# A change to a kernel

A Trainium2 kernel in raw Bass. Each change is traced through the code before it is run; then its result is given, and at the end why.

## The inputs

From the reference program:

~~~python
kernel_name = 'mk_recurrent_d1_jaxref_r8_36e326'
~~~

The reference program's inputs, by name, type and shape:

~~~text
L0_attn_x: float32 [16, 256, 128]
L0_attn_W_in: float32 [3, 128, 128]
L0_attn_b_in: float32 [3, 128]
L0_attn_params_log: float32 [3, 128]
L0_attn_W_mid: float32 [2, 128, 128]
L0_attn_b_mid: float32 [2, 128]
L0_attn_w1_w: float32 [128, 128]
L0_attn_w1_b: float32 [128]
L0_attn_w2_w: float32 [128, 128]
L0_attn_w2_b: float32 [128]
L0_attn_ln_g: float32 [128]
L0_attn_ln_b: float32 [128]
L0_ffn_W1: float32 [8, 128, 512]
L0_ffn_W2: float32 [8, 512, 128]
L0_ffn_Wg: float32 [128, 8]
L0_ffn_bg: float32 [8]
~~~

## The kernel

This version passes the check below. Parts that the changes do not touch are left out, as marked.

~~~python
from contextlib import ExitStack
import concourse.bass as bass
from concourse import mybir
P = 128
F32 = mybir.dt.float32
F32R = mybir.dt.float32r
BF16 = mybir.dt.bfloat16
I32 = mybir.dt.int32
ALU = mybir.AluOpType
ACT = mybir.ActivationFunctionType
AX_X = mybir.AxisListType.X
CH = 4
EPS = 1e-5
TWO_PI = 6.283185307179586
TWO_PI_HI = 6.28125
TWO_PI_LO = TWO_PI - TWO_PI_HI
def lru_moe(nc, x, W_small, columns, rows, W1, W2, Wg, bg, out):
    B, T, D = x.shape
    _, E, H = W1.shape
    NB = B * T // (P * CH)
    NT = NB * CH
    K = T // CH
    HALF = NB // 2
    BPH = B // 2
    COLS = BPH * K
    HC = H // P
    NTILE = NT + E - 1
    NTOK = B * T
    RW = D + 4
    RING = 4
    NBLK = 2 * CH
    EARLY = 6
    HEAD = 10
    ROUNDS = (NTILE - 2 - HEAD) // RING
    NWORD = -(-NTILE // RING)
    WCH = H
    NWCH = E * H // WCH
    UP_DMA = 4
    ACT_J = CH - 1
    WARM = 8
    XB = 4
    PAIRS = NB // 2
    assert EARLY > CH and EARLY % 4 == 2 and D == P and K * 2 == P and H == 512 and E == 8 and NB == 8 and HEAD % RING == 2
    xs_dram = nc.dram_tensor("sorted_rows", (NTILE * P, RW), F32, kind="Internal").ap()
    gate_dram = nc.dram_tensor("gate_rows", (NTOK + RING * P, D), F32, kind="Internal").ap()
    ctx = ExitStack()
    with ctx:
        def sb(name, shape, dt=F32):
            return ctx.enter_context(nc.sbuf_tensor(name, shape, dt))
        def sem(name):
            return ctx.enter_context(nc.semaphore(name))
        bank = [ctx.enter_context(nc.psum_tensor(f"bank{i}", [P, 512], F32)) for i in range(8)]
        x_sb = sb("x_sb", [P, NB, CH, D])
        xn = sb("xn", [P, NT, RW])
        x_h = sb("x_h", [P, CH, NB * P], F32R)
# ... lines 56 to 66 left out
        w1b_c, w2b_c = cols_sb[:, 8:9], cols_sb[:, 9:10]
        g_row = sb("g_row", [P, D])
        b_row = sb("b_row", [P, D])
        bg_row = sb("bg_row", [P, E])
        ident = sb("ident", [P, P])
        tri = sb("tri", [P, P], BF16)
        ones_b = sb("ones_b", [P, P], BF16)
        neg_half = sb("neg_half", [P, HALF])
        eps_c = sb("eps_c", [P, 1])
        e_minus = sb("e_minus", [P, E])
        tile_at = sb("tile_at", [P, NTILE])
        pexp = sb("pexp", [P, 3])
        mag = sb("mag", [P, 2])
        ang = sb("ang", [P, 6])
        angi = sb("angi", [P, 1], I32)
        pw = sb("pw", [P, 3, 2, CH + 1])
# ... lines 83 to 104 left out
        fmv = sb("fmv", [P, NT, 2])
        fveps = sb("fveps", [P, NT])
        fnmean = sb("fnmean", [P, NT])
        frstd = sb("frstd", [P, NT])
        fnmr = sb("fnmr", [P, NT])
# ... lines 110 to 119 left out
        token = sb("token", [P, NTILE], I32)
        rot = sb("rot", [P, 4, COLS])
        ra, rb, rc, rd = rot[:, 0, :], rot[:, 1, :], rot[:, 2, :], rot[:, 3, :]
        tabt = rot[:, 0, 0:4 * (K // 2 + 1)].rearrange("p (a b k) -> p a b k", a=2, b=2)
        ones_f = rot[:, 3, 0:E * (NT + 1)]
        carry = sb("carry", [P, 2, NB * P])
        s_sb = sb("s_sb", [P, NB, CH, D])
        fill = sb("fill", [P, RING, RW])
        v_h = sb("v_h", [P, CH, 2, D], F32R)
        v_l = sb("v_l", [P, CH, 2, D], F32R)
        xs_in = sb("xs_in", [P, RING, RW])
        xs_h = sb("xs_h", [P, 2, P], F32R)
        xs_l = sb("xs_l", [P, 2, P], F32R)
        ht = sb("ht", [P, 2, H])
        th = sb("th", [P, 2, D])
        gate = sb("gate", [P, RING, D])
        blk = sb("blk", [P, 8, COLS])
        outT, g1, yT = blk[:, 0:4, :], blk[:, 4:6, :], blk[:, 6:8, :]
        hid = blk[:, EARLY % 4:EARLY % 4 + 2, :]
        early = blk[:, :, :].rearrange("p a b -> p (a b)")
        def part(at, *shape):
            n = 1
            for d in shape:
                n *= d
            names = " ".join("abc"[:len(shape)])
            return early[:, at:at + n].rearrange(f"p ({names}) -> p {names}", **dict(zip("abc", shape)))
        tv = part(0, CH - 1, 2, D)
        tvp = part(768, CH - 1, 2, D)
        wtmp = part(1536, 2, CH, D)
        lg = part(2816, NT, E)
        posm = part(2816, E, NT)
        cand = part(3072, NT, E)
        aug = part(3328, E, NT + 1)
        base = part(3592, E, NT + 1)
        onehot = early[:, 3856:3856 + E * NT // 2].bitcast(BF16).rearrange("p (e n) -> p e n", e=E)
        tcmp = part(768, NTILE, E - 1)
        m_0 = part(0, D)[:, :]
        x_in = [sem(f"x_in{i}") for i in range(NB)]
        par_in = sem("par_in")
        win_in = sem("win_in")
        wmid_in = sem("wmid_in")
        row_in = sem("row_in")
# ... lines 162 to 167 left out
        dve_step = sem("dve_step")
        act_step = sem("act_step")
        fill_ready = sem("fill_ready")
        eps_ready = sem("eps_ready")
        filled = sem("filled")
        wgH_ready = sem("wgH_ready")
        wgL_ready = sem("wgL_ready")
# ... lines 175 to 188 left out
        bc_ready = sem("bc_ready")
# ... lines 190 to 206 left out
        tex_ready = sem("tex_ready")
# ... lines 208 to 217 left out
        ytok_ready = sem("ytok_ready")
        fstat_ready = sem("fstat_ready")
        frstd_ready = sem("frstd_ready")
        row_ready = sem("row_ready")
        sorted_out = sem("sorted_out")
# ... lines 223 to 226 left out
        up_done = sem("up_done")
        hid_ready = sem("hid_ready")
        hT_done = sem("hT_done")
        ht_ready = sem("ht_ready")
        down_done = sem("down_done")
        th_ready = sem("th_ready")
        gate_ready = sem("gate_ready")
        gate_out = [sem(f"gate_out{i}") for i in range(RING)]
        gate_ld = [sem(f"gate_ld{i}") for i in range(NB)]
        early_ready = sem("early_ready")
        sn_ready = sem("sn_ready")
        half0_ready = sem("half0_ready")
        half1_ready = sem("half1_ready")
        stored = sem("stored")
        ps_wT = bank[4]
        ps_vT = [bank[4], bank[6]]
        ps_x = [bank[0], bank[1], bank[7], bank[5]]
        ps_lg = bank[2]
        ps_rt = bank[3]
        ps_v = [[bank[4], bank[5]], [bank[6], bank[7]]]
        ps_m, ps_mb = bank[0], bank[1]
        ps_o = [bank[0], bank[1]]
        ps_1 = [bank[2], bank[3]]
        ps_2 = [bank[6], bank[7]]
        ps_y = [bank[4], bank[5]]
        ps_xs = [bank[0], bank[2]]
        ps_up = [bank[1], bank[3]]
        ps_hT = [bank[6], bank[7]]
        ps_dn = [bank[4], bank[5]]
        x_dram = x.rearrange("b t d -> (b t) d").rearrange("(g p j) d -> g p j d", p=P, j=CH)
        out_dram = out.rearrange("b t d -> (b t) d").rearrange("(g p j) d -> g p j d", p=P, j=CH)
        gate_v = gate_dram[0:NTOK, :].rearrange("(g p j) d -> g p j d", p=P, j=CH)
        gate_in = xn[:, :, 0:D].rearrange("p (g j) d -> p g j d", j=CH)
        up_dram, down_dram = W1.rearrange("d e h -> d (e h)"), W2.rearrange("p e c d -> p (e c d)")
        def bk(ap):
            return ap.rearrange("p (b k) -> p b k", k=K)
        def over_b(tab):
            return tab.unsqueeze(1).broadcast_to([P, BPH, K])
        def s_blk(b):
            hf, j = divmod(b, CH)
            return s_sb[:, hf * HALF:(hf + 1) * HALF, j, :]
        def q3(ap):
            return ap.rearrange("p (q d) -> p q d", d=D)
        block = ctx.enter_context(nc.Block())
        @block.sync
        def _(sp):
            for bb in range(NB):
                sp.dma_start(x_sb[:, bb, :, :], x_dram[bb]).then_inc(x_in[bb], 16)
                if bb == 1:
                    sp.dma_start(wg[:, :], Wg).then_inc(win_in, 16)
            sp.dma_start(w_small[:, 3:7, :], W_small[:, 3:7, :]).then_inc(wmid_in, 16)
            sp.dma_start(bg_row[:, :], bg.rearrange("(a d) -> a d", a=1).broadcast_to([P, E])).then_inc(row_in, 16)
            sp.dma_start(g_row[:, :], rows[0:1, :].broadcast_to([P, D])).then_inc(row_in, 16)
            sp.dma_start(b_row[:, :], rows[1:2, :].broadcast_to([P, D])).then_inc(row_in, 16)
            sp.wait_ge(fill_ready, 1)
            rounds = NTILE // RING
            whole = rounds * RING * P
            for u in range(RING):
                sp.dma_start(xs_dram[0:whole, :].rearrange("(i u p) c -> u p i c", u=RING, p=P)[u],
                             fill[:, u, :].unsqueeze(1).broadcast_to([P, rounds, RW])).then_inc(filled, 16)
            sp.dma_start(xs_dram[whole:NTILE * P, :].rearrange("(u p) c -> p u c", p=P),
                         fill[:, 0:NTILE - rounds * RING, :]).then_inc(filled, 16)
            for i in range(UP_DMA):
                cols = slice(i * E * H // UP_DMA, (i + 1) * E * H // UP_DMA)
                sp.dma_start(up_l[:, cols].bitcast(F32), up_dram[:, cols]).then_inc(up_in[i], 16)
            sp.dma_start(down_w[:, :], down_dram).then_inc(down_in, 16)
            sp.wait_ge(sorted_out, 16 * NT)
            def load(t, r):
                sp.dma_start(xs_in[:, r, :], xs_dram[bass.ds(t * P, P), :]).then_inc(xs_ld[r], 16)
            for t in range(RING):
                load(t, t)
            rounds = NTILE // RING - 1
            with sp.Fori(0, rounds) as i:
                for u in range(RING):
                    sp.wait_ge(xsL_ready, i * RING + u + 1)
                    load(i * RING + u + RING, u)
            for t in range((rounds + 1) * RING, NTILE):
                sp.wait_ge(xsL_ready, t - RING + 1)
                load(t, t % RING)
            for r in range(RING):
                sp.wait_ge(gate_out[r], 16 * ((NTILE - r + RING - 1) // RING))
            for bb in [*range(HALF, NB), *range(HALF)]:
                sp.dma_start(gate_in[:, bb, :, :], gate_v[bb]).then_inc(gate_ld[bb], 16)
            for bb in range(HALF):
                sp.wait_ge(half0_ready, bb + 1)
                sp.dma_start(out_dram[bb], x_sb[:, bb, :, :]).then_inc(stored, 16)
            for j in range(CH):
                sp.wait_ge(half1_ready, j + 1)
                sp.dma_start(out_dram[HALF:NB, :, j, :].rearrange("g p d -> p g d"),
                             x_sb[:, HALF:NB, j, :]).then_inc(stored, 16)
            sp.wait_ge(stored, 16 * (HALF + CH))
        @block.gpsimd
        def _(pool):
            G = nc.gpsimd
            count = [0]
            def mark(ins):
                count[0] += 1
                ins.then_inc(pool_step, 1)
            def link(ins):
                mark(ins)
                pool.wait_ge(pool_step, count[0])
            mark(G.memset(ident[:], 0.0))
            mark(G.memset(tri[:], 1.0))
            mark(G.memset(fill[:], 0.0))
            G.memset(neg_half[:], -0.5)
            mark(G.memset(pw[:, :, :, 0:1], 0.0))
            mark(G.memset(tab[:, :, 0:1], 0.0))
            G.memset(eps_c[:], EPS).then_inc(eps_ready, 1)
            for i in range(RING):
                G.memset(eights[:, i:i + 1], float(E ** i))
# ... lines 337 to 353 left out
            def normalise(bb):
                pool.wait_ge(rstd_ready, bb // 2 + 1)
                for j in range(ACT_J, CH):
                    n = bb * CH + j
                    last = G.tensor_scalar(xn[:, n, 0:D], x_sb[:, bb, j, :], mv[:, n, 0:1], rstd[:, n:n + 1],
                                           ALU.subtract, ALU.mult)
                last.then_inc(xnp_ready, 1)
# ... lines 361 to 370 left out
            def extend_pw(n):
                extend(pw, [pwt[:, i, :, 0:2 * (n + 1)].rearrange("p a (c l) -> p a c l", c=2) for i in range(2)], n)
# ... lines 373 to 409 left out
            G.tensor_tensor(bm[:], bm[:], bin_c[:, 2:3], ALU.add).then_inc(table_ready, 1)
            pool.wait_ge(filled, 16 * (RING + 1))
            pool.wait_ge(slot_ready, 1)
            for n in range(NT):
                G.indirect_dma_start(out=xs_dram, out_offset=bass.IndirectOffsetOnAxis(ap=slot[:, n:n + 1], axis=0),
                                     in_=xn[:, n, :], in_offset=None).then_inc(sorted_out, 16)
            def inverse_std(b, done):
                n = slice(b * HALF, (b + 1) * HALF)
                mark(G.tensor_scalar(fveps[:, n], fmv[:, n, 1], EPS, None, ALU.add))
                link(G.tensor_scalar(fnmean[:, n], fmv[:, n, 0], -1.0, None, ALU.mult))
                link(G.tensor_tensor(frstd[:, n], fveps[:, n], neg_half[:], ALU.pow))
                G.tensor_tensor(fnmr[:, n], fnmean[:, n], frstd[:, n], ALU.mult).then_inc(done, 1)
            def normalise_s(j):
                pool.wait_ge(frstd_ready, j + 1)
                for q in range(HALF):
                    n = j * HALF + q
                    mark(G.tensor_scalar(s_blk(j)[:, q, :], s_blk(j)[:, q, :], frstd[:, n:n + 1], fnmr[:, n:n + 1],
                                         ALU.mult, ALU.add))
            def affine(j, row, op):
                pool.wait_ge(pool_step, count[0])
                mark(G.tensor_tensor(s_blk(j), s_blk(j), row[:].unsqueeze(1).broadcast_to([P, HALF, D]), op))
            pool.wait_ge(row_ready, 2)
            for j in range(EARLY - 2):
                pool.wait_ge(fstat_ready, j + 1)
                inverse_std(j, frstd_ready)
            normalise_s(0)
            affine(0, g_row, ALU.mult)
            affine(0, b_row, ALU.add)
            for t in range(NTILE):
# ... lines 439 to 441 left out
                if t < 2:
                    pool.wait_ge(fstat_ready, EARLY - 1 + t)
                    inverse_std(EARLY - 2 + t, frstd_ready)
                j, stage_of = divmod(t + 3, 5)
                if 0 < j < EARLY:
                    if stage_of == 0:
                        normalise_s(j)
                    elif stage_of == 2:
                        affine(j, g_row, ALU.mult)
                    elif stage_of == 4 and j < EARLY - 1:
                        affine(j, b_row, ALU.add)
                    elif stage_of == 4:
                        pool.wait_ge(pool_step, count[0])
                        G.tensor_tensor(s_blk(j), s_blk(j), b_row[:].unsqueeze(1).broadcast_to([P, HALF, D]),
                                        ALU.add).then_inc(early_ready, 1)
            def combine(bb):
                pool.wait_ge(gate_ld[bb], 16)
                link(G.tensor_tensor(s_sb[:, bb, :, :], s_sb[:, bb, :, :], gate_in[:, bb, :, :], ALU.mult))
                G.tensor_tensor(x_sb[:, bb, :, :], x_sb[:, bb, :, :], s_sb[:, bb, :, :],
                                ALU.add).then_inc(half0_ready, 1)
            pool.wait_ge(pool_step, count[0])
            for bb in range(HALF):
                combine(bb)
            for k in range(EARLY, NBLK):
                pool.wait_ge(fstat_ready, k + 1)
                inverse_std(k, frstd_ready)
        @block.scalar
        def _(act):
            S = nc.scalar
            act.dma_start(cols_sb[:, :], columns).then_inc(par_in, 16)
            act.dma_start(w_small[:, 0:3, :], W_small[:, 0:3, :]).then_inc(win_in, 16)
            act.wait_ge(par_in, 16)
            S.activation(pexp[:], plog, ACT.Exp).then_inc(act_step, 1)
            act.wait_ge(act_step, 1)
            S.activation(mag[:, 0:1], pexp[:, 0:1], ACT.Exp, scale=-1.0)
            S.activation(mag[:, 1:2], pexp[:, 0:1], ACT.Exp, scale=-float(CH)).then_inc(exp_ready, 1)
            act.wait_ge(win_in, 32)
            S.copy(wg_h, wg[:]).then_inc(wgH_ready, 1)
# ... lines 480 to 483 left out
            def deviation(pair):
                act.wait_ge(stat_ready, 2 * pair + 2)
                n = slice(2 * pair * CH, 2 * (pair + 1) * CH)
                S.activation(std[:, n], mv[:, n, 1], ACT.Sqrt, bias=eps_c[:, 0:1]).then_inc(std_ready, 1)
            def normalise(bb):
                act.wait_ge(rstd_ready, bb // 2 + 1)
                for j in range(ACT_J):
                    n = bb * CH + j
                    last = S.activation(xn[:, n, 0:D], x_sb[:, bb, j, :], ACT.Identity,
                                        bias=nmr[:, n:n + 1], scale=rstd[:, n:n + 1])
                last.then_inc(xn_ready, 1)
            def upper_x(bb):
                act.wait_ge(xT_done, bb + 1)
                S.copy(x_h[:, :, bb * P:(bb + 1) * P],
                       ps_x[bb % XB][:, :].rearrange("p (j c) -> p j c", j=CH)).then_inc(xH_ready, 1)
# ... lines 499 to 511 left out
            act.wait_ge(lam_ready, 1)
            S.mul(decay[:], pw[:, 1, 1, 0:1].broadcast_to([P, COLS]), mag[:, 1:2]).then_inc(decay_ready, 1)
            act.wait_ge(row_in, 16 * 3)
            S.mul(g_row[:], g_row[:], 0.5).then_inc(row_ready, 1)
            S.mul(b_row[:], b_row[:], 0.5).then_inc(row_ready, 1)
            act.wait_ge(wmid_in, 16)
            for l in range(1, CH + 1):
# ... lines 519 to 527 left out
            S.copy(m_h[:, 1:CH, :], ps_m[:, D:CH * D]).then_inc(mH_ready, 1)
            def block_step(b, first, last):
                if b <= last:
                    act.wait_ge(o_done, b + 1)
                    if b >= 4:
                        act.wait_ge(y_ready, b - 3)
                    if b == 1:
                        act.wait_ge(tex_ready, 1)
                    S.activation(outT[:, b % 4, :], ps_o[b % 2][:, :], ACT.Identity,
                                 bias=obias[:, b % CH:b % CH + 1]).then_inc(outT_ready, 1)
                k = b - 1
                if first <= k <= last:
                    act.wait_ge(w1_done, k + 1)
                    if k >= 2:
                        act.wait_ge(w2_done, k - 1)
                    S.activation(g1[:, k % 2, :], ps_1[k % 2][:, :], ACT.Gelu,
                                 bias=w1b_c[:, 0:1]).then_inc(g1_ready, 1)
                k = b - 3
                if first <= k <= last:
                    act.wait_ge(yT_done, k + 1)
                    S.copy(s_blk(k), q3(ps_y[k % 2][:, :])).then_inc(ytok_ready, 1)
            for b in range(EARLY + 1):
                block_step(b, 0, EARLY - 1)
            def step(t, s):
                if s + 1 < NTILE:
                    act.wait_ge(xsT_done, t + 2)
                    S.copy(xs_h[:, (s + 1) % 2, :], ps_xs[(s + 1) % 2][:, 0:P]).then_inc(xsH_ready, 1)
                if s < NTILE:
                    act.wait_ge(up_done, t + 1)
                    if s >= 2:
                        act.wait_ge(hT_done, t - 1)
                    S.activation(hid[:, s % 2, :], ps_up[s % 2][:, :], ACT.Gelu_apprx_tanh).then_inc(hid_ready, 1)
                if 0 <= s - 1 < NTILE:
                    act.wait_ge(hT_done, t)
                    if s >= 3:
                        act.wait_ge(down_done, t - 2)
                    S.copy(ht[:, (s - 1) % 2, :], ps_hT[(s - 1) % 2][:, :]).then_inc(ht_ready, 1)
                if s == NTILE + 1:
                    block_step(EARLY, EARLY, NBLK - 1)
                if s >= 2:
                    act.wait_ge(down_done, t - 1)
                    S.activation(th[:, s % 2, :], ps_dn[s % 2][:, 0:D], ACT.Tanh, scale=0.5).then_inc(th_ready, 1)
            act.wait_ge(xsT_done, 1)
            S.copy(xs_h[:, 0, :], ps_xs[0][:, 0:P]).then_inc(xsH_ready, 1)
            block_step(EARLY + 1, 0, EARLY - 1)
            for t in range(HEAD):
                step(t, t)
                if t == 0:
                    block_step(EARLY + 2, 0, EARLY - 1)
            with act.Fori(0, ROUNDS) as i:
                for u in range(RING):
                    step(i * RING + HEAD + u, HEAD + u)
            for t in range(HEAD + ROUNDS * RING, NTILE + 2):
                step(t, t)
            def normalise_s(k):
                act.wait_ge(frstd_ready, k + 1)
                for q in range(HALF):
                    n = k * HALF + q
                    last = S.activation(s_blk(k)[:, q, :], s_blk(k)[:, q, :], ACT.Identity,
                                        bias=fnmr[:, n:n + 1], scale=frstd[:, n:n + 1])
                last.then_inc(sn_ready, 1)
            for b in range(EARLY + 1, NBLK + 3):
                block_step(b, EARLY, NBLK - 1)
                if EARLY <= b - 4 < NBLK - 1:
                    normalise_s(b - 4)
        @block.vector
        def _(dve):
            V = nc.vector
            count = [0]
            def mark(ins):
                count[0] += 1
                ins.then_inc(dve_step, 1)
            def settle():
                dve.wait_ge(dve_step, count[0])
            def link(ins):
                mark(ins)
                settle()
            def lower(dst, whole, upper):
                return V.tensor_tensor(dst, whole, upper.bitcast(F32), ALU.subtract)
            def stats(bb):
                dve.wait_ge(x_in[bb], 16)
                for j in range(CH):
                    mark(V.bn_stats(st[:, bb * CH + j, :], x_sb[:, bb, j, :]))
                settle()
                for j in range(CH):
                    last = V.bn_aggr(mv[:, bb * CH + j, :], st[:, bb * CH + j, :])
                last.then_inc(stat_ready, 1)
            def lower_x(bb):
                dve.wait_ge(xH_ready, bb + 1)
                lower(x_l[:, :, bb * P:(bb + 1) * P], ps_x[bb % XB][:, :].rearrange("p (j c) -> p j c", j=CH),
                      x_h[:, :, bb * P:(bb + 1) * P]).then_inc(xL_ready, 1)
            def inverse_std(pair):
                dve.wait_ge(std_ready, pair + 1)
                n = slice(2 * pair * CH, 2 * (pair + 1) * CH)
                link(V.reciprocal(rstd[:, n], std[:, n]))
                V.scalar_tensor_tensor(out=nmr[:, n], in0=mv[:, n, 0], scalar=-1.0, in1=rstd[:, n],
                                       op0=ALU.mult, op1=ALU.mult).then_inc(rstd_ready, 1)
# ... lines 625 to 676 left out
            V.tensor_tensor(onehot, pick[:].unsqueeze(1).broadcast_to([P, E, NT]),
                            e_minus[:].unsqueeze(2).broadcast_to([P, E, NT]), ALU.is_equal).then_inc(onehot_ready, 1)
            dve.wait_ge(count_done, 1)
            before = ps_rt[:, 0:E * NT].rearrange("p (e n) -> p e n", e=E)
# ... lines 681 to 692 left out
            def rotate(hf):
                vr, vi = ps_v[hf]
                br, bi = vbias[:, 0:1], vbias[:, 1:2]
                dve.wait_ge(vin_done, 2 * hf + 2)
                if hf:
                    dve.wait_ge(carry_ready, 2 * hf)
                for dst, src, b, tb in ((ra, vr, br, cosk), (rb, vi, bi, sink), (rc, vi, bi, cosk), (rd, vr, br, sink)):
                    last = V.scalar_tensor_tensor(out=bk(dst), in0=bk(src[:]), scalar=b, in1=over_b(tb),
                                                  op0=ALU.add, op1=ALU.mult)
                last.then_inc(rot_ready, 1)
            def scan(hf):
                dve.wait_ge(rot_ready, hf + 1)
                mark(V.tensor_tensor(ra, ra, rb, ALU.add))
                link(V.tensor_tensor(rc, rc, rd, ALU.subtract))
                mark(V.tensor_tensor_scan(rb, decay[:], ra, 0.0, ALU.mult, ALU.add))
                mark(V.tensor_tensor_scan(rd, decay[:], rc, 0.0, ALU.mult, ALU.add))
            def rotate_back_products(hf, c):
                tab_r, tab_i = ((cosk, sink), (sink, cosk))[c]
                settle()
                if c:
                    dve.wait_ge(carry_ready, 2 * hf + 1)
                mark(V.tensor_tensor(bk(ra), bk(rb), over_b(tab_r), ALU.mult))
                mark(V.tensor_tensor(bk(rc), bk(rd), over_b(tab_i), ALU.mult))
            def rotate_back_sum(hf, c):
                settle()
                V.tensor_tensor(bk(carry[:, c, hf * COLS:(hf + 1) * COLS])[:, :, 1:K], bk(ra)[:, :, 0:K - 1],
                                bk(rc)[:, :, 0:K - 1], (ALU.subtract, ALU.add)[c]).then_inc(carry_ready, 1)
            def rotate_back(hf, c):
                rotate_back_products(hf, c)
                rotate_back_sum(hf, c)
            dve.wait_ge(table_ready, 1)
            rotate(0)
            def carry_weights(l):
                dve.wait_ge(wtmp_ready, 1)
                V.scalar_tensor_tensor(out=b_w[:, l - 1, :], in0=wm[:, 0, :], scalar=glam[:, 1, l:l + 1],
                                       in1=wtmp[:, 0, l - 1, :], op0=ALU.mult, op1=ALU.subtract)
                V.scalar_tensor_tensor(out=c_w[:, l - 1, :], in0=wm[:, 0, :], scalar=glam[:, 0, l:l + 1],
                                       in1=wtmp[:, 1, l - 1, :], op0=ALU.mult, op1=ALU.subtract).then_inc(bc_ready, 1)
            scan(0)
            dve.wait_ge(m_done, 1)
# ... lines 733 to 745 left out
            def lower_w(c):
                cols = slice(c * WCH, (c + 1) * WCH)
                dve.wait_ge(wH_ready, c + 1)
                lower(up_l[:, cols], up_l[:, cols].bitcast(F32), up_h[:, cols]).then_inc(wL_ready, 1)
            def block_step(b, first, last):
                k = b - 2
                if first <= k <= last:
                    dve.wait_ge(w2_done, k + 1)
                    if k >= 2:
                        dve.wait_ge(yT_done, k - 1)
                    V.scalar_tensor_tensor(out=yT[:, k % 2, :], in0=ps_2[k % 2][:, :], scalar=w2b_c[:, 0:1],
                                           in1=outT[:, k % 4, :], op0=ALU.add, op1=ALU.add).then_inc(y_ready, 1)
                k = b - 3
                if first <= k <= last:
                    dve.wait_ge(ytok_ready, k + 1)
                    for q in range(HALF):
                        mark(V.bn_stats(fst[:, k * HALF + q, :], s_blk(k)[:, q, :]))
                    settle()
                    for q in range(HALF):
                        fin = V.bn_aggr(fmv[:, k * HALF + q, :], fst[:, k * HALF + q, :])
                    fin.then_inc(fstat_ready, 1)
            link(V.tensor_tensor(tcmp, tile_at[:].unsqueeze(2).broadcast_to([P, NTILE, E - 1]),
                                 base[:, 1:E, 0].unsqueeze(1).broadcast_to([P, NTILE, E - 1]), ALU.is_ge))
            dve.wait_ge(const_ready, 1)
            link(V.tensor_reduce(tex_f[:].rearrange("p m i -> p (m i)")[:, 0:NTILE], tcmp, AX_X, ALU.add))
            link(V.tensor_tensor(tex_f[:], tex_f[:], eights[:].unsqueeze(1).broadcast_to([P, NWORD + 1, RING]),
                                 ALU.mult))
            link(V.tensor_reduce(tex_r[:], tex_f[:], AX_X, ALU.add))
            V.scalar_tensor_tensor(out=tex[:], in0=tex_r[:, 1:NWORD + 1, 0], scalar=float(E ** RING),
                                   in1=tex_r[:, 0:NWORD, 0], op0=ALU.mult, op1=ALU.add).then_inc(tex_ready, 1)
            block_step(2, 0, EARLY - 1)
            rotate_back(1, 0)
            rotate_back(1, 1)
            for b in range(3, EARLY + 1):
                for c in range(4 * (b - 3), min(4 * (b - 2), NWCH)):
                    lower_w(c)
                block_step(b, 0, EARLY - 1)
            def lower_xs(t, s):
                dve.wait_ge(xsH_ready, t + 1)
                V.tensor_copy(token[:, bass.ds(t, 1)], xs_in[:, s % RING, D:D + 1].bitcast(I32))
                lower(xs_l[:, s % 2, :], ps_xs[s % 2][:, 0:P], xs_h[:, s % 2, :]).then_inc(xsL_ready, 1)
            def silu2(t, s, rnd):
                dve.wait_ge(th_ready, t + 1)
                if s >= RING:
                    dve.wait_ge(gate_out[s % RING], rnd * 16)
                V.scalar_tensor_tensor(out=gate[:, s % RING, :], in0=th[:, s % 2, :], scalar=1.0,
                                       in1=ps_dn[s % 2][:, 0:D], op0=ALU.add, op1=ALU.mult).then_inc(gate_ready, 1)
            def step(t, s, rnd):
                if s + 1 < NTILE:
                    lower_xs(t + 1, s + 1)
                if s >= 2:
                    silu2(t - 2, s - 2, rnd)
            lower_xs(0, 0)
            block_step(EARLY + 1, 0, EARLY - 1)
            for t in range(HEAD):
                step(t, t, (t - 2) // RING)
                if t == 0:
                    block_step(EARLY + 2, 0, EARLY - 1)
            with dve.Fori(0, ROUNDS) as i:
                for u in range(RING):
                    step(i * RING + HEAD + u, HEAD + u, i + (HEAD + u - 2) // RING)
            for t in range(HEAD + ROUNDS * RING, NTILE + 2):
                step(t, t, (t - 2) // RING)
            def combine(k):
                y, xk = s_blk(k), x_sb[:, HALF:NB, k - CH, :]
                mark(V.tensor_tensor(y, y, gate_in[:, HALF:NB, k - CH, :], ALU.mult))
                settle()
                V.tensor_tensor(xk, xk, y, ALU.add).then_inc(half1_ready, 1)
            def prepare(k):
                j = k - CH
                gk, xk, t = gate_in[:, HALF:NB, j, :], x_sb[:, HALF:NB, j, :], q3(rot[:, j, :])
                mark(V.tensor_tensor(t, gk, b_row[:].unsqueeze(1).broadcast_to([P, HALF, D]), ALU.mult))
                settle()
                mark(V.tensor_tensor(xk, xk, t, ALU.add))
                mark(V.tensor_tensor(gk, gk, g_row[:].unsqueeze(1).broadcast_to([P, HALF, D]), ALU.mult))
            def finish(k):
                j = k - CH
                y, xk = s_blk(k), x_sb[:, HALF:NB, j, :]
                settle()
                if k < NBLK - 1:
                    dve.wait_ge(sn_ready, k - EARLY + 1)
                    link(V.tensor_tensor(y, y, gate_in[:, HALF:NB, j, :], ALU.mult))
                    V.tensor_tensor(xk, xk, y, ALU.add).then_inc(half1_ready, 1)
                    return
                for q in range(HALF):
                    mark(V.scalar_tensor_tensor(out=y[:, q, :], in0=y[:, q, :], scalar=fmv[:, k * HALF + q, 0:1],
                                                in1=gate_in[:, HALF + q, j, :], op0=ALU.subtract, op1=ALU.mult))
                dve.wait_ge(frstd_ready, k + 1)
                settle()
                for q in range(HALF):
                    last = V.scalar_tensor_tensor(out=xk[:, q, :], in0=y[:, q, :],
                                                  scalar=frstd[:, k * HALF + q:k * HALF + q + 1],
                                                  in1=xk[:, q, :], op0=ALU.mult, op1=ALU.add)
                last.then_inc(half1_ready, 1)
            dve.wait_ge(row_ready, 2)
            block_step(EARLY + 2, EARLY, NBLK - 1)
            for bb in range(HALF, NB):
                dve.wait_ge(gate_ld[bb], 16)
            dve.wait_ge(early_ready, 1)
            for k in range(CH, EARLY):
                combine(k)
            block_step(EARLY + 3, EARLY, NBLK - 1)
            for k in range(EARLY, NBLK):
                prepare(k)
            block_step(EARLY + 4, EARLY, NBLK - 1)
            for k in range(EARLY, NBLK):
                finish(k)
        @block.tensor
        def _(pe):
            mm, tr = nc.tensor.matmul, nc.tensor.transpose
            def mm3(dst, a_h, a_l, b_h, b_l, start, stop):
                mm(dst, a_h, b_h, start=start, stop=False)
                mm(dst, a_h, b_l, start=False, stop=False)
                return mm(dst, a_l, b_h, start=False, stop=stop)
            pe.wait_ge(const_ready, 1)
            pe.wait_ge(win_in, 16 * 2)
            tr(ps_wT[:, 0:D], wi[:, 0, :], ident[:])
            tr(ps_wT[:, D:2 * D], wi[:, 1, :], ident[:]).then_inc(wT_done, 1)
            def logits(bb):
                pe.wait_ge(xL_ready, bb + 1)
                for j in range(CH):
                    n = bb * CH + j
                    tok = slice(bb * P, (bb + 1) * P)
                    dst = ps_lg[:, 2 * n * E:2 * (n + 1) * E]
                    mm(dst, x_h[:, j, tok], wg_hl[:, :], start=True, stop=False)
                    last = mm(dst[:, 0:E], x_l[:, j, tok], wg_h, start=False, stop=True)
                return last
            def busy(n):
                for _ in range(n):
                    mm(ps_rt[:, 0:P], ones_b[:], ones_b[:], start=True, stop=True)
# ... lines 876 to 896 left out
            def chunk_sums(hf, c):
                cols = slice(hf * COLS, (hf + 1) * COLS)
                for i in range(CH):
                    l = CH - 1 - i
                    last = mm3(ps_v[hf][c][:, :], v_h[:, l, c, :], v_l[:, l, c, :], x_h[:, i, cols], x_l[:, i, cols],
                               start=(i == 0), stop=(i == CH - 1))
                last.then_inc(vin_done, 1)
# ... lines 904 to 918 left out
            pe.wait_ge(mL_ready, 1)
            def block_step(b, first, last):
                if b <= last:
                    hf, j = divmod(b, CH)
                    cols = slice(hf * COLS, (hf + 1) * COLS)
                    o = ps_o[b % 2][:, :]
                    if b >= 2:
                        pe.wait_ge(outT_ready, b - 1)
                    if b == EARLY:
                        pe.wait_ge(xsL_ready, NTILE)
                    for i in range(j + 1):
                        mm3(o, m_h[:, j - i, :], m_l[:, j - i, :], x_h[:, i, cols], x_l[:, i, cols],
                            start=(i == 0), stop=False)
                    pe.wait_ge(carry_ready, 2 * hf + 2)
                    pe.wait_ge(bc_ready, j + 1)
                    mm(o, b_w[:, j, :], carry[:, 0, cols], start=False, stop=False)
                    mm(o, c_w[:, j, :], carry[:, 1, cols], start=False, stop=True).then_inc(o_done, 1)
                k = b - 1
                if first <= k <= last:
                    pe.wait_ge(outT_ready, k + 1)
                    mm(ps_1[k % 2][:, :], w1s, outT[:, k % 4, :], start=True, stop=True).then_inc(w1_done, 1)
                k = b - 2
                if first <= k <= last:
                    pe.wait_ge(g1_ready, k + 1)
                    if k == 0:
                        pe.wait_ge(rot_ready, 2)
                    if k >= 2:
                        pe.wait_ge(y_ready, k - 1)
                    mm(ps_2[k % 2][:, :], w2s, g1[:, k % 2, :], start=True, stop=True).then_inc(w2_done, 1)
                k = b - 3
                if first <= k <= last:
                    pe.wait_ge(y_ready, k + 1)
                    if k >= 2:
                        pe.wait_ge(ytok_ready, k - 1)
                    for q in range(HALF):
                        fin = tr(ps_y[k % 2][:, q * P:(q + 1) * P], yT[:, k % 2, q * P:(q + 1) * P], ident[:])
                    fin.then_inc(yT_done, 1)
            for b in range(EARLY + 1):
                block_step(b, 0, EARLY - 1)
            def transpose_x(t, s, rnd):
                r = s % RING
                pe.wait_ge(xs_ld[r], rnd * 16 + 16)
                tr(ps_xs[s % 2][:, 0:P], xs_in[:, r, 0:D], ident[:]).then_inc(xsT_done, 1)
            def experts(m):
                word = pe.value_load(tex[0:1, bass.ds(m, 1)], min_val=0, max_val=E ** 8 - 1)
                return [((word >> (3 * i)) & (E - 1)) * H for i in range(8)]
            def up(t, s, e):
                dst, a_h, a_l = ps_up[s % 2][:, :], xs_h[:, s % 2, :], xs_l[:, s % 2, :]
                pe.wait_ge(xsL_ready, t + 1)
                mm3(dst, a_h, a_l, up_h[:, bass.ds(e, H)], up_l[:, bass.ds(e, H)],
                    start=True, stop=True).then_inc(up_done, 1)
            def transpose_h(t, s):
                pe.wait_ge(hid_ready, t + 1)
                for c in range(HC):
                    last = tr(ps_hT[s % 2][:, c * P:(c + 1) * P], hid[:, s % 2, c * P:(c + 1) * P], ident[:])
                last.then_inc(hT_done, 1)
            def down(t, s, e):
                dst = ps_dn[s % 2][:, 0:D]
                pe.wait_ge(ht_ready, t + 1)
                if s >= 2:
                    pe.wait_ge(gate_ready, t - 1)
                for c in range(HC):
                    last = mm(dst, ht[:, s % 2, c * P:(c + 1) * P], down_w[:, bass.ds(e + c * D, D)],
                              start=(c == 0), stop=(c == HC - 1))
                last.then_inc(down_done, 1)
            def first_part(t, s, rnd, e):
                if s + 1 < NTILE:
                    transpose_x(t + 1, s + 1, rnd)
                if s < NTILE:
                    up(t, s, e)
                if 0 <= s - 1 < NTILE:
                    transpose_h(t - 1, s - 1)
            def steps(t0, s0, n, m, rnd_of, between=None):
                e = experts(m)
                lo = RING * ((s0 - 2) // RING) if s0 else 0
                for u in range(n):
                    s = s0 + u
                    if between:
                        between(s)
                    if s >= 2:
                        down(t0 + u - 2, s - 2, e[s - 2 - lo])
                    first_part(t0 + u + 1, s + 1, rnd_of(u), e[s + 1 - lo] if s + 1 < NTILE else None)
            def head(s):
                if s == 0:
                    block_step(EARLY + 2, 0, EARLY - 1)
                elif s == 2:
                    pe.wait_ge(down_in, 16)
                    pe.wait_ge(ytok_ready, EARLY)
            def tail(s):
                if s == NTILE + 1:
                    block_step(EARLY, EARLY, NBLK - 1)
            pe.wait_ge(outT_ready, EARLY)
            transpose_x(0, 0, 0)
            block_step(EARLY + 1, 0, EARLY - 1)
            pe.wait_ge(tex_ready, 1)
            pe.wait_ge(wL_ready, NWCH)
            pe.wait_ge(g1_ready, EARLY)
            first_part(0, 0, 0, experts(0)[0])
            steps(0, 0, 6, 0, lambda u: (u + 2) // RING, head)
            steps(6, 6, RING, 1, lambda u: (u + 8) // RING)
            with pe.Fori(0, ROUNDS) as i:
                steps(i * RING + HEAD, HEAD, RING, i + (HEAD - 2) // RING, lambda u: i + (HEAD + u + 2) // RING)
            t = HEAD + ROUNDS * RING
            steps(t, t, NTILE + 2 - t, (t - 2) // RING, lambda u: (t + u + 2) // RING, tail)
            pe.wait_ge(hid_ready, NTILE)
            pe.wait_ge(gate_ready, NTILE)
            for b in range(EARLY + 1, NBLK + 3):
                block_step(b, EARLY, NBLK - 1)
def kernel(L0_attn_x, L0_attn_W_in, L0_attn_b_in, L0_attn_params_log, L0_attn_W_mid, L0_attn_b_mid,
           L0_attn_w1_w, L0_attn_w1_b, L0_attn_w2_w, L0_attn_w2_b, L0_attn_ln_g, L0_attn_ln_b,
           L0_ffn_W1, L0_ffn_W2, L0_ffn_Wg, L0_ffn_bg):
    import numpy as np
    import concourse.bacc as bacc
    from concourse.bass_utils import run_bass_kernel_spmd
    E, H, D = L0_ffn_W2.shape
    laid_out = {
        "x": L0_attn_x,
        "w_small": np.concatenate([L0_attn_W_in, L0_attn_W_mid, L0_attn_w1_w[None], L0_attn_w2_w[None]]
                                  ).transpose(1, 0, 2),
        "columns": np.concatenate([L0_attn_params_log, L0_attn_b_in, L0_attn_b_mid, L0_attn_w1_b[None],
                                   L0_attn_w2_b[None]]).transpose(1, 0),
        "rows": np.stack([L0_attn_ln_g, L0_attn_ln_b]),
        "w1": np.asarray(L0_ffn_W1).transpose(1, 0, 2),
        "w2": np.asarray(L0_ffn_W2).reshape(E, H // P, P, D).transpose(2, 0, 1, 3),
        "wg": L0_ffn_Wg,
        "bg": L0_ffn_bg,
    }
    nc = bacc.Bacc("TRN2", target_bir_lowering=False, num_devices=1)
    arrays, args = {}, []
    for name, value in laid_out.items():
        a = np.ascontiguousarray(value)
        arrays[f"{name}_dram"] = a
        args.append(nc.dram_tensor(f"{name}_dram", a.shape, mybir.dt.from_np(a.dtype), kind="ExternalInput").ap())
    out = nc.dram_tensor("out_dram", L0_attn_x.shape, F32, kind="ExternalOutput").ap()
    lru_moe(nc, *args, out)
    r = run_bass_kernel_spmd(nc, [arrays], core_ids=[0])
    return r.results[0]["out_dram"]
~~~

## The check

Each version is built for the chip and then run in the instruction-level simulator with its race detector on. The run must end, and the outputs must be finite and agree with the reference within bounds. A version can fail by a data race, a semaphore race, a deadlock, NaN or inf, wrong values, a read of memory that it has not written, or a refusal by the build. The simulator fills memory that was never written with NaN and refuses most reads of bytes that still belong to an earlier tile.

## Change 1, to the kernel above

~~~diff
--- before.py
+++ after.py
@@ -29,7 +29,7 @@
     RW = D + 4
     RING = 4
     NBLK = 2 * CH
-    EARLY = 6
+    EARLY = NBLK - 1
     HEAD = 10
     ROUNDS = (NTILE - 2 - HEAD) // RING
     NWORD = -(-NTILE // RING)
@@ -40,7 +40,7 @@
     WARM = 8
     XB = 4
     PAIRS = NB // 2
-    assert EARLY > CH and EARLY % 4 == 2 and D == P and K * 2 == P and H == 512 and E == 8 and NB == 8 and HEAD % RING == 2
+    assert D == P and K * 2 == P and H == 512 and E == 8 and NB == 8 and HEAD % RING == 2
     xs_dram = nc.dram_tensor("sorted_rows", (NTILE * P, RW), F32, kind="Internal").ap()
     gate_dram = nc.dram_tensor("gate_rows", (NTOK + RING * P, D), F32, kind="Internal").ap()
     ctx = ExitStack()
@@ -73,6 +73,7 @@
         ones_b = sb("ones_b", [P, P], BF16)
         neg_half = sb("neg_half", [P, HALF])
         eps_c = sb("eps_c", [P, 1])
+        unread = sb("unread", [P, 1])
         e_minus = sb("e_minus", [P, E])
         tile_at = sb("tile_at", [P, NTILE])
         pexp = sb("pexp", [P, 3])
@@ -135,7 +136,7 @@
         gate = sb("gate", [P, RING, D])
         blk = sb("blk", [P, 8, COLS])
         outT, g1, yT = blk[:, 0:4, :], blk[:, 4:6, :], blk[:, 6:8, :]
-        hid = blk[:, EARLY % 4:EARLY % 4 + 2, :]
+        hid = [blk[:, (EARLY + i) % 4, :] for i in range(2)]
         early = blk[:, :, :].rearrange("p a b -> p (a b)")
         def part(at, *shape):
             n = 1
@@ -152,7 +153,7 @@
         aug = part(3328, E, NT + 1)
         base = part(3592, E, NT + 1)
         onehot = early[:, 3856:3856 + E * NT // 2].bitcast(BF16).rearrange("p (e n) -> p e n", e=E)
-        tcmp = part(768, NTILE, E - 1)
+        tcmp = fill[:, :, :].rearrange("p u c -> p (u c)")[:, 0:NTILE * (E - 1)].rearrange("p (t e) -> p t e", e=E - 1)
         m_0 = part(0, D)[:, :]
         x_in = [sem(f"x_in{i}") for i in range(NB)]
         par_in = sem("par_in")
@@ -234,7 +235,6 @@
         gate_out = [sem(f"gate_out{i}") for i in range(RING)]
         gate_ld = [sem(f"gate_ld{i}") for i in range(NB)]
         early_ready = sem("early_ready")
-        sn_ready = sem("sn_ready")
         half0_ready = sem("half0_ready")
         half1_ready = sem("half1_ready")
         stored = sem("stored")
@@ -249,10 +249,11 @@
         ps_1 = [bank[2], bank[3]]
         ps_2 = [bank[6], bank[7]]
         ps_y = [bank[4], bank[5]]
-        ps_xs = [bank[0], bank[2]]
-        ps_up = [bank[1], bank[3]]
-        ps_hT = [bank[6], bank[7]]
-        ps_dn = [bank[4], bank[5]]
+        par = EARLY % 2
+        ps_xs = [bank[par], bank[2 + par]]
+        ps_up = [bank[1 - par], bank[3 - par]]
+        ps_hT = [bank[6 + par], bank[7 - par]]
+        ps_dn = [bank[4 + par], bank[5 - par]]
         x_dram = x.rearrange("b t d -> (b t) d").rearrange("(g p j) d -> g p j d", p=P, j=CH)
         out_dram = out.rearrange("b t d -> (b t) d").rearrange("(g p j) d -> g p j d", p=P, j=CH)
         gate_v = gate_dram[0:NTOK, :].rearrange("(g p j) d -> g p j d", p=P, j=CH)
@@ -305,7 +306,7 @@
                 load(t, t % RING)
             for r in range(RING):
                 sp.wait_ge(gate_out[r], 16 * ((NTILE - r + RING - 1) // RING))
-            for bb in [*range(HALF, NB), *range(HALF)]:
+            for bb in [0, *range(HALF, NB), *range(1, HALF)]:
                 sp.dma_start(gate_in[:, bb, :, :], gate_v[bb]).then_inc(gate_ld[bb], 16)
             for bb in range(HALF):
                 sp.wait_ge(half0_ready, bb + 1)
@@ -460,11 +461,12 @@
                 G.tensor_tensor(x_sb[:, bb, :, :], x_sb[:, bb, :, :], s_sb[:, bb, :, :],
                                 ALU.add).then_inc(half0_ready, 1)
             pool.wait_ge(pool_step, count[0])
-            for bb in range(HALF):
-                combine(bb)
+            combine(0)
             for k in range(EARLY, NBLK):
                 pool.wait_ge(fstat_ready, k + 1)
                 inverse_std(k, frstd_ready)
+            for bb in range(1, HALF):
+                combine(bb)
         @block.scalar
         def _(act):
             S = nc.scalar
@@ -531,13 +533,13 @@
                     act.wait_ge(o_done, b + 1)
                     if b >= 4:
                         act.wait_ge(y_ready, b - 3)
-                    if b == 1:
-                        act.wait_ge(tex_ready, 1)
                     S.activation(outT[:, b % 4, :], ps_o[b % 2][:, :], ACT.Identity,
                                  bias=obias[:, b % CH:b % CH + 1]).then_inc(outT_ready, 1)
                 k = b - 1
                 if first <= k <= last:
                     act.wait_ge(w1_done, k + 1)
+                    if k == 0:
+                        act.wait_ge(bc_ready, CH)
                     if k >= 2:
                         act.wait_ge(w2_done, k - 1)
                     S.activation(g1[:, k % 2, :], ps_1[k % 2][:, :], ACT.Gelu,
@@ -548,6 +550,9 @@
                     S.copy(s_blk(k), q3(ps_y[k % 2][:, :])).then_inc(ytok_ready, 1)
             for b in range(EARLY + 1):
                 block_step(b, 0, EARLY - 1)
+            def load_table(func):
+                S.activation(unread[:], eps_c[:], func)
+            load_table(ACT.Gelu_apprx_tanh)
             def step(t, s):
                 if s + 1 < NTILE:
                     act.wait_ge(xsT_done, t + 2)
@@ -556,14 +561,12 @@
                     act.wait_ge(up_done, t + 1)
                     if s >= 2:
                         act.wait_ge(hT_done, t - 1)
-                    S.activation(hid[:, s % 2, :], ps_up[s % 2][:, :], ACT.Gelu_apprx_tanh).then_inc(hid_ready, 1)
+                    S.activation(hid[s % 2], ps_up[s % 2][:, :], ACT.Gelu_apprx_tanh).then_inc(hid_ready, 1)
                 if 0 <= s - 1 < NTILE:
                     act.wait_ge(hT_done, t)
                     if s >= 3:
                         act.wait_ge(down_done, t - 2)
                     S.copy(ht[:, (s - 1) % 2, :], ps_hT[(s - 1) % 2][:, :]).then_inc(ht_ready, 1)
-                if s == NTILE + 1:
-                    block_step(EARLY, EARLY, NBLK - 1)
                 if s >= 2:
                     act.wait_ge(down_done, t - 1)
                     S.activation(th[:, s % 2, :], ps_dn[s % 2][:, 0:D], ACT.Tanh, scale=0.5).then_inc(th_ready, 1)
@@ -579,17 +582,9 @@
                     step(i * RING + HEAD + u, HEAD + u)
             for t in range(HEAD + ROUNDS * RING, NTILE + 2):
                 step(t, t)
-            def normalise_s(k):
-                act.wait_ge(frstd_ready, k + 1)
-                for q in range(HALF):
-                    n = k * HALF + q
-                    last = S.activation(s_blk(k)[:, q, :], s_blk(k)[:, q, :], ACT.Identity,
-                                        bias=fnmr[:, n:n + 1], scale=frstd[:, n:n + 1])
-                last.then_inc(sn_ready, 1)
-            for b in range(EARLY + 1, NBLK + 3):
+            load_table(ACT.Gelu)
+            for b in range(EARLY, NBLK + 3):
                 block_step(b, EARLY, NBLK - 1)
-                if EARLY <= b - 4 < NBLK - 1:
-                    normalise_s(b - 4)
         @block.vector
         def _(dve):
             V = nc.vector
@@ -764,6 +759,7 @@
                     for q in range(HALF):
                         fin = V.bn_aggr(fmv[:, k * HALF + q, :], fst[:, k * HALF + q, :])
                     fin.then_inc(fstat_ready, 1)
+            dve.wait_ge(filled, 16 * (RING + 1))
             link(V.tensor_tensor(tcmp, tile_at[:].unsqueeze(2).broadcast_to([P, NTILE, E - 1]),
                                  base[:, 1:E, 0].unsqueeze(1).broadcast_to([P, NTILE, E - 1]), ALU.is_ge))
             dve.wait_ge(const_ready, 1)
@@ -806,50 +802,31 @@
                     step(i * RING + HEAD + u, HEAD + u, i + (HEAD + u - 2) // RING)
             for t in range(HEAD + ROUNDS * RING, NTILE + 2):
                 step(t, t, (t - 2) // RING)
-            def combine(k):
-                y, xk = s_blk(k), x_sb[:, HALF:NB, k - CH, :]
-                mark(V.tensor_tensor(y, y, gate_in[:, HALF:NB, k - CH, :], ALU.mult))
-                settle()
-                V.tensor_tensor(xk, xk, y, ALU.add).then_inc(half1_ready, 1)
-            def prepare(k):
-                j = k - CH
-                gk, xk, t = gate_in[:, HALF:NB, j, :], x_sb[:, HALF:NB, j, :], q3(rot[:, j, :])
-                mark(V.tensor_tensor(t, gk, b_row[:].unsqueeze(1).broadcast_to([P, HALF, D]), ALU.mult))
-                settle()
-                mark(V.tensor_tensor(xk, xk, t, ALU.add))
-                mark(V.tensor_tensor(gk, gk, g_row[:].unsqueeze(1).broadcast_to([P, HALF, D]), ALU.mult))
             def finish(k):
-                j = k - CH
-                y, xk = s_blk(k), x_sb[:, HALF:NB, j, :]
-                settle()
-                if k < NBLK - 1:
-                    dve.wait_ge(sn_ready, k - EARLY + 1)
-                    link(V.tensor_tensor(y, y, gate_in[:, HALF:NB, j, :], ALU.mult))
-                    V.tensor_tensor(xk, xk, y, ALU.add).then_inc(half1_ready, 1)
-                    return
+                y = s_blk(k)
                 for q in range(HALF):
                     mark(V.scalar_tensor_tensor(out=y[:, q, :], in0=y[:, q, :], scalar=fmv[:, k * HALF + q, 0:1],
-                                                in1=gate_in[:, HALF + q, j, :], op0=ALU.subtract, op1=ALU.mult))
+                                                in1=g_row[:], op0=ALU.subtract, op1=ALU.mult))
                 dve.wait_ge(frstd_ready, k + 1)
                 settle()
                 for q in range(HALF):
-                    last = V.scalar_tensor_tensor(out=xk[:, q, :], in0=y[:, q, :],
-                                                  scalar=frstd[:, k * HALF + q:k * HALF + q + 1],
-                                                  in1=xk[:, q, :], op0=ALU.mult, op1=ALU.add)
-                last.then_inc(half1_ready, 1)
+                    mark(V.scalar_tensor_tensor(out=y[:, q, :], in0=y[:, q, :],
+                                                scalar=frstd[:, k * HALF + q:k * HALF + q + 1],
+                                                in1=b_row[:], op0=ALU.mult, op1=ALU.add))
+            def combine(k):
+                y, xk = s_blk(k), x_sb[:, HALF:NB, k - CH, :]
+                link(V.tensor_tensor(y, y, gate_in[:, HALF:NB, k - CH, :], ALU.mult))
+                V.tensor_tensor(xk, xk, y, ALU.add).then_inc(half1_ready, 1)
             dve.wait_ge(row_ready, 2)
-            block_step(EARLY + 2, EARLY, NBLK - 1)
+            for b in range(EARLY + 2, NBLK + 3):
+                block_step(b, EARLY, NBLK - 1)
+            for k in range(EARLY, NBLK):
+                finish(k)
             for bb in range(HALF, NB):
                 dve.wait_ge(gate_ld[bb], 16)
             dve.wait_ge(early_ready, 1)
-            for k in range(CH, EARLY):
+            for k in range(CH, NBLK):
                 combine(k)
-            block_step(EARLY + 3, EARLY, NBLK - 1)
-            for k in range(EARLY, NBLK):
-                prepare(k)
-            block_step(EARLY + 4, EARLY, NBLK - 1)
-            for k in range(EARLY, NBLK):
-                finish(k)
         @block.tensor
         def _(pe):
             mm, tr = nc.tensor.matmul, nc.tensor.transpose
@@ -970,7 +947,7 @@
             def transpose_h(t, s):
                 pe.wait_ge(hid_ready, t + 1)
                 for c in range(HC):
-                    last = tr(ps_hT[s % 2][:, c * P:(c + 1) * P], hid[:, s % 2, c * P:(c + 1) * P], ident[:])
+                    last = tr(ps_hT[s % 2][:, c * P:(c + 1) * P], hid[s % 2][:, c * P:(c + 1) * P], ident[:])
                 last.then_inc(hT_done, 1)
             def down(t, s, e):
                 dst = ps_dn[s % 2][:, 0:D]
@@ -1004,9 +981,6 @@
                 elif s == 2:
                     pe.wait_ge(down_in, 16)
                     pe.wait_ge(ytok_ready, EARLY)
-            def tail(s):
-                if s == NTILE + 1:
-                    block_step(EARLY, EARLY, NBLK - 1)
             pe.wait_ge(outT_ready, EARLY)
             transpose_x(0, 0, 0)
             block_step(EARLY + 1, 0, EARLY - 1)
@@ -1019,10 +993,10 @@
             with pe.Fori(0, ROUNDS) as i:
                 steps(i * RING + HEAD, HEAD, RING, i + (HEAD - 2) // RING, lambda u: i + (HEAD + u + 2) // RING)
             t = HEAD + ROUNDS * RING
-            steps(t, t, NTILE + 2 - t, (t - 2) // RING, lambda u: (t + u + 2) // RING, tail)
+            steps(t, t, NTILE + 2 - t, (t - 2) // RING, lambda u: (t + u + 2) // RING)
             pe.wait_ge(hid_ready, NTILE)
             pe.wait_ge(gate_ready, NTILE)
-            for b in range(EARLY + 1, NBLK + 3):
+            for b in range(EARLY, NBLK + 3):
                 block_step(b, EARLY, NBLK - 1)
 def kernel(L0_attn_x, L0_attn_W_in, L0_attn_b_in, L0_attn_params_log, L0_attn_W_mid, L0_attn_b_mid,
            L0_attn_w1_w, L0_attn_w1_b, L0_attn_w2_w, L0_attn_w2_b, L0_attn_ln_g, L0_attn_ln_b,
~~~

### Trace

1. The diff in order.
 - EARLY 6→7, shape assert relaxed.
 - New `unread` [P,1].
 - `hid` becomes a list: blk slots (7+0)%4=3 and (7+1)%4=0.
 - `tcmp` moves from blk to `fill`.
 - `sn_ready` removed.
 - par=1, so ps_xs=[bank1,bank3], ps_up=[bank0,bank2], ps_hT=[bank7,bank6], ps_dn=[bank5,bank4].
 - Gate load order is 0,4,5,6,7,1,2,3.
 - Pool: combine(0), then inverse_std(7), then combine(1..3).
 - ACT: the `tex_ready` wait goes, `bc_ready >= CH` before g1(0) arrives, `load_table` runs twice, `normalise_s` goes, and block_step(7) moves after the loop.
 - DVE: a wait on `filled`; `prepare` removed; `finish` and `combine` rewritten.
 - PE: `hid[s % 2]`, tail removed, last loop from 7.

2. Sizes. K=64, NB=8, NT=32, NTILE=39, COLS=512, B=16, ROUNDS=(39-12)//4=6. The HEAD steps are 0..9, the rolled steps 10..33 and the tail steps 34..40. Space grows by one small tensor.

3. Does `tcmp` fit and is `fill` free? 39*7=273 of 4*132=528 floats. `dve.wait_ge(filled, 16 * (RING + 1))` equals SP's five DMAs at 16 each, so every DMA read of `fill` has landed. SP issues them after `fill_ready` only, so this makes no cycle. The write is linked before the reduce.

4. ACT no longer waits for tex before outT(1). Which old blk contents can it hit? outT[1] is floats 512..1023, holding tv and tvp. `o_done >= 2` follows the PE's wait `bc_ready >= j + 1` and its chunk sums, which read v_h and v_l. tcmp is no longer there. wtmp is 1536..2559, that is outT[3] and g1[0]. outT(3) needs o_done 4, hence bc_ready 4; g1(0) has the new wait for 4. g1[1] overlaps lg and posm, whose routing uses precede the carry weights on DVE as far as printed. The exact readers of tv are in left-out lines. `base` sits in yT[1], which DVE itself writes after the linked tcmp read.

5. hid against outT at the start. hid[0] is slot 3 (block 3) and hid[1] slot 0 (block 4). up(0) is issued after PE block_step(8), whose k=5 part waits `y_ready >= 6`; y(3) and y(4) have therefore read their slots, and w1 of both is older on the PE. ACT writes hid after up_done. Closed. At the end, outT(7) writes slot 3; the last hid[0] user is tile 38, and ACT step 39 waited hT_done 39.

6. Banks entering the expert loop.
 - transpose_x(0) writes bank1, last ps_o of block 5; `outT_ready >= 7` covers it.
 - transpose_x(1) writes bank3 (ps_1 of block 5), covered by `g1_ready >= 7`.
 - up(0) writes bank0 (ps_o of block 6), covered by outT 7.
 - up(1) writes bank2 (ps_1 of block 6), covered by g1 7.
 - transpose_h(0) writes bank7 (ps_2 of block 5) and y_ready 7 was waited in block_step(9). transpose_h(1) writes bank6 (ps_2 of block 6), covered by the same 7.
 - down(0) writes bank5 and down(1) bank4, after `ytok_ready >= 7` in head(2).
 No clash. In a middle trip t=20, bank use alternates as before: up(20) follows hid_ready 19 from the previous transpose_h.

7. Banks leaving. Block 7 o goes to bank1 = ps_xs[0] (tile 38), after `xsL_ready >= 39`. ps_1[1]=bank3 held tile 37, also covered. ps_2[1]=bank7 held hT of tile 38, and down(38) waited ht_ready 39. ps_y[1]=bank5 held down of tile 38, covered by `gate_ready >= NTILE`, which follows the tanh read as well.

8. Do the waits of blocks 5 and 6 form a cycle? PE block_step(8) needs g1_ready 7 and y_ready 6. ACT block_step(7) gives g1(6) after w1_done 7 and w2_done 5. DVE block_step(7) gives y(5) after w2_done 6. DVE lower_xs(0) needs xsH 1, which ACT gives after block_step(7) and xsT_done 1, already issued by the PE. block_step(9) needs y_ready 7 (DVE block_step(8)), yT_done 7 and ytok 7 in turn. All are produced before they are needed. lower_w runs c=0..3 and 4..7 at b=3 and 4, so wL_ready reaches 8.

9. Pool. range(5) waits fstat 1..5; t=0,1 wait 6 and 7. Stage j=6 runs at t=27..31, so `early_ready` is signalled. combine(0) needs gate_ld[0], loaded first; fstat_ready 8 then comes from DVE block_step(10), which does not depend on Pool. half1_ready gets four increments from combine(4..7). No deadlock.

10. New table loads. `unread` is written twice by ACT and never read; many ACT completions are observed between the two. eps_c was already an ACT bias; the wait for eps_ready is in left-out lines.

11. DVE end. The loop is b=9, 10 with first=last=7. At b=10: four bn_stats marked, `settle()`, then four `V.bn_aggr(fmv[:, k * HALF + q, :], ...)`, the last with `fin.then_inc(fstat_ready, 1)`. These aggregates are not marked. The next DVE instruction is in finish(7): `scalar=fmv[:, k * HALF + q, 0:1]`, columns 28..31. Does any wait separate them? The row_ready wait is earlier; `dve.wait_ge(frstd_ready, k + 1)` and `settle()` come after these four reads. Nothing on DVE waits on fstat_ready.

12. What covered it before? The old block_step(10) was followed by finish(6), whose `link` waited for a DVE instruction issued after the aggregates, and only then finish(7). With EARLY=7, `range(EARLY, NBLK)` holds only k=7, so that cover is gone, as is the `settle()` at the head of finish (which counted marks only).

13. Does the queue order save it? The Trainium skill's VectorE page says that the DRAIN does not make a same-engine read-after-write safe, naming a [P,1] statistic used as the next op's scalar, and that one intervening op removed the stale read on the chip. Here q=0 has three aggregates between write and read, and q=3 has three multiplies, so values may well be right. That is spacing, not a semaphore; the kernel settles every other such pair (bn_stats to bn_aggr, reciprocal to nmr). The accesses to fmv stay unordered.

14. The rest of finish and combine. The first four marks are settled before the second set reads y; combine(4)'s `link` waits for all marks of finish before combine(7). The arithmetic (y-mean)*g*rstd+b, times gate, plus x matches the Pool path. Operands are legal.

15. Weighing. Banks, slots, counts and progress all close. The open place is fmv of block 7, written by bn_aggr and read as a scalar by the following scalar_tensor_tensor with no wait, on every schedule. A race detector that demands semaphores for same-engine read-after-write should report it there, before any value difference could show.

Verdict before the run: it fails with a data race (chance of passing: 12 in 100).

### Result

The version failed with a data race.

~~~text
RaceCondition: Single-core race (core 0)
READ(fmv) without proper synchronization with prior op WRITE(fmv) which is DVE instruction #354, but this READ is only synchronized with DVE instructions through #353.
Prior Instruction I-1596 : DVE BNStatsAggregate wait:S[dve_step]>=110 out=[dt.float32@fmv_set+56:[[64, 128], [1, 2]]] in=[dt.float32@fst_set+168:[[192, 128], [1, 6]]] 
Current Instruction I-1600 : DVE TensorScalarPtr out=[dt.float32@s_sb_set+2432:[[4096, 128], [1, 128]]] in=[dt.float32@s_sb_set+2432:[[4096, 128], [1, 128]], dt.float32@fmv_set+56:[[64, 128], [1, 1]], dt.float32@g_row_set:[[128, 128], [1, 128]]] op0=AluOpType.subtract reverse0=False op1=AluOpType.mult reverse1=False apply_transpose=False is_tensor_scalar_addr=False is_scalar_tensor_tensor=True is_tensor_tensor_scan=False negate_second_output=False  update:S[dve_step]++1
~~~

## Trying a fix

Steps 11 and 12 found this fault. Prior I-1596 (#354) writes fmv_set+56, which is tile 28, q=0 of block 7. Current I-1600 reads that address as its scalar in finish(7), synchronized only through #353. The repair must wait for fstat_ready 8 before those reads.

~~~diff
--- before.py
+++ after.py
@@ -805,4 +805,5 @@
             def finish(k):
                 y = s_blk(k)
+                dve.wait_ge(fstat_ready, k + 1)
                 for q in range(HALF):
                     mark(V.scalar_tensor_tensor(out=y[:, q, :], in0=y[:, q, :], scalar=fmv[:, k * HALF + q, 0:1],
~~~

The last of the four aggregates carries the eighth fstat_ready increment, so the wait for 8 orders all four fmv columns before their scalar reads. DVE block_step(10) precedes it, so no cycle arises, and Pool waits for the same count. The remaining risk is a second race that the first hid, such as reuse of the tv area by outT(1), whose readers are in left-out lines. The printed waits support a pass. Chance of passing: 84 in 100.

The patched version passed the check.

The run confirms that the one added wait closes the reported race and that no second fault shows in the check; the patched version was not run on a chip. The patch cures the fault and keeps the whole change. It gives up only issuing the first four operations of `finish(7)` before the last aggregate completes. The wait could equally stand just before the loop that calls `finish`. The forecast's doubt about the readers of tv was a guess at left-out lines.

## Why change 1 failed

The rule: a read of what the same DVE queue wrote needs a semaphore wait that covers the writer, or an explicit drain. In the passing kernel `finish(6)` lay between, and its `link` waited on an instruction issued after the aggregates. The DVE queue is strict FIFO, so a wait on the fourth aggregate's increment covers all four.

On a chip: the Trainium skill says the DRAIN does not make such a read safe, but that one intervening DVE op removed the stale value in its measurements. Each pair here has three between. Harm is therefore unlikely; not run, and not measured for bn_aggr.

The trace in hindsight. The verdict before the run was right. Step 11 decided it, with step 12 naming the lost cover.

The patched version adds one wait and passes, which settles for the check the doubts closed in steps 3 to 10: `tcmp` in `fill`, the `hid` slots, the bank permutation, the wait counts and the Pool order. Steps 4 and 10 leaned on left-out lines, for the readers of tv and for the wait on `eps_ready`. In step 13 the claim that the kernel "settles every other such pair" can be checked for printed lines only.

To carry over. When a change removes or reorders work between a DVE write and a later DVE read of the same bytes, look for a wait that covers the writer, through its own increment or that of a later DVE instruction. A `settle()` counts only marked instructions, so it covers the write only if the writer or an instruction issued after it is among those counted.
